# A change to a kernel

A Trainium2 kernel in raw Bass. Each change is traced through the code before it is run; then its result is given, and at the end why.

## The inputs

From the reference program:

~~~python
kernel_name = 'mk_adj_preln_d1_adj_r2_3d62bc'
_drawn_inputs = setup_inputs
def setup_inputs(seed: int=0):
    np.random.seed(seed)
    _w = jnp.asarray
    def _rec_inputs():
        import jax
        import jax.numpy as jnp
        _gk = jax.random.key(seed)
        x = 7.22e-05 + 1 * jax.random.normal(jax.random.fold_in(_gk, 1), (64, 128, 128), jnp.float32)
        _a = jax.random.bernoulli(jax.random.fold_in(_gk, 2), 0.03125, (64, 128, 128))
        _a = jnp.logical_or(_a, jnp.swapaxes(_a, -1, -2))
        _a = jnp.logical_or(_a, jnp.eye(128, dtype=bool))
        _af = _a.astype(jnp.float32)
        adj = _af
        _nm = jnp.ones((64, 128), dtype=bool)
        nodemask = jnp.where(_nm, 1.0, 0.0).astype(jnp.float32)
        return (x, adj, nodemask)
    x, adj, nodemask = _rec_inputs()
    def _L0_gnn_setup():
        import jax, jax.numpy as jnp
        import numpy as np
        B, N, D, C, L = (64, 256, 128, 128, 5)
        EDGE_P = 0.02
        def _gru_cell(m, h, w_ih, w_hh, b_ih, b_hh):
            gi = m @ w_ih.T + b_ih
            gh = h @ w_hh.T + b_hh
            i_r, i_z, i_n = jnp.split(gi, 3, axis=-1)
            h_r, h_z, h_n = jnp.split(gh, 3, axis=-1)
            r = jax.nn.sigmoid(i_r + h_r)
            z = jax.nn.sigmoid(i_z + h_z)
            n = jnp.tanh(i_n + r * h_n)
            return (1.0 - z) * n + z * h
        key = jax.random.key(seed)
        ks = jax.random.split(key, 8)
        x = jax.random.normal(ks[0], (B, N, D), dtype=jnp.float32)
        adj = (jax.random.uniform(ks[1], (B, N, N)) < EDGE_P).astype(jnp.float32)
        mask = jnp.ones((B, N), dtype=jnp.float32)
        s = 1.0 / np.sqrt(C).astype(np.float32)
        weight = jax.random.uniform(ks[2], (L, C, C), minval=-s, maxval=s, dtype=jnp.float32)
        w_ih = jax.random.uniform(ks[3], (3 * C, C), minval=-s, maxval=s, dtype=jnp.float32)
        w_hh = jax.random.uniform(ks[4], (3 * C, C), minval=-s, maxval=s, dtype=jnp.float32)
        b_ih = jax.random.uniform(ks[5], (3 * C,), minval=-s, maxval=s, dtype=jnp.float32)
        b_hh = jax.random.uniform(ks[6], (3 * C,), minval=-s, maxval=s, dtype=jnp.float32)
        return dict(x=x, adj=adj, mask=mask, weight=weight, w_ih=w_ih, w_hh=w_hh, b_ih=b_ih, b_hh=b_hh)
    _L0_gnn_all = _L0_gnn_setup()
    _L0_gnn_in = {k: v for k, v in _L0_gnn_all.items() if k in ('weight', 'w_ih', 'w_hh', 'b_ih', 'b_hh')}
    del _L0_gnn_all
    return {'x': x, 'adj': adj, 'nodemask': nodemask, 'L0_gnn_weight': _L0_gnn_in['weight'], 'L0_gnn_w_ih': _L0_gnn_in['w_ih'], 'L0_gnn_w_hh': _L0_gnn_in['w_hh'], 'L0_gnn_b_ih': _L0_gnn_in['b_ih'], 'L0_gnn_b_hh': _L0_gnn_in['b_hh']}
def setup_inputs(seed=0):
    import zlib
    import numpy as np
    out = dict(_drawn_inputs(seed))
    spreads = {}
    factors = {}
    for name, (base, spread) in spreads.items():
        noise = np.random.default_rng([zlib.crc32(name.encode()), seed]).standard_normal(out[name].shape)
        drawn = base * np.exp(spread * noise) if base else spread * noise
        out[name] = jnp.asarray(drawn.astype(out[name].dtype))
    for name, factor in factors.items():
        out[name] = (out[name] * factor).astype(out[name].dtype)
    return out
~~~

## The kernel

This version passes the check below. Lines that stand in the diff are not repeated here, as marked.

~~~python
from contextlib import ExitStack
import concourse.bass as bass
from concourse import mybir
ALU = mybir.AluOpType
# ... lines 5 to 16 stand in the diff
    B, L = x.shape[0], weight_t.shape[1]
    GROUPS = B // GRAPHS
    WAVES = GROUPS // SLOTS
    ITEMS = L * SLOTS
    V = 2 * GATES * P
    KEPT = (L - 1) * SLOTS
    assert x.shape[1] == P and x.shape[2] == P and GROUPS % SLOTS == 0 and L >= 3 and WAVES >= 2
    x_g = x.rearrange("(g b) n d -> g n b d", b=GRAPHS)
    adj_g = adj.rearrange("(g b) i j -> g i b j", b=GRAPHS)
    out_g = out.rearrange("(g b) n d -> g n b d", b=GRAPHS)
    with ExitStack() as ctx:
        def sb(name, shape, dt=F32):
            return ctx.enter_context(nc.sbuf_tensor(name, shape, dt))
        def bank(name):
            return ctx.enter_context(nc.psum_tensor(name, [P, COLS], F32))
        def sem(name):
            return ctx.enter_context(nc.semaphore(name))
        wt = sb("wt", [P, L, P])
        wih = sb("wih", [P, GATES * P])
        whh = sb("whh", [P, GATES * P])
        whh_hl = sb("whh_hl", [P, V], F32R)
        v_all = sb("v_all", [P, L * V], F32R)
        v_cur = sb("v_cur", [P, V], F32R)
        bih = sb("bih", [P, GATES])
        bhh = sb("bhh", [P, GATES])
# ... lines 42 to 70 stand in the diff
        res_loaded = [sem(f"res_loaded{s}") for s in range(SLOTS)]
        stored = [sem(f"stored{s}") for s in range(SLOTS)]
        zeroed, ident_ready, bias_ready = sem("zeroed"), sem("ident_ready"), sem("bias_ready")
        whh_hi_ready, whh_lo_ready = sem("whh_hi_ready"), sem("whh_lo_ready")
        v_done, v_hi_ready, v_lo_ready = sem("v_done"), sem("v_hi_ready"), sem("v_lo_ready")
        t_done, agg_done = sem("t_done"), sem("agg_done")
        r_done, z_done, hn_done, in_done = sem("r_done"), sem("z_done"), sem("hn_done"), sem("in_done")
        nat_hi_ready, nat_lo_ready = sem("nat_hi_ready"), sem("nat_lo_ready")
        agg_hi_ready, agg_lo_ready = sem("agg_hi_ready"), sem("agg_lo_ready")
        r_ready, z_ready, n_ready = sem("r_ready"), sem("z_ready"), sem("n_ready")
        rhn_ready, pre_n_ready = sem("rhn_ready"), sem("pre_n_ready")
        diff_ready, zdiff_ready, h_ready = sem("diff_ready"), sem("zdiff_ready"), sem("h_ready")
# ... lines 83 to 90 stand in the diff
        def v_part(layer, part):
            return v_all[:, layer * V + part * V // 2:layer * V + (part + 1) * V // 2]
        def graphs(t):
            return t.rearrange("p (b c) -> p b c", b=GRAPHS)
        def item(w, layer, s):
            return w * ITEMS + layer * SLOTS + s
        def kept_before(kind, s):
            return s > 0 if kind == FIRST else kind == MIDDLE or s == 0
        def kept(w, layer, s):
            return w * KEPT + layer * SLOTS + s
        def layers(eng, body):
            def rest(w, after):
                with eng.Fori(1, L - 1) as layer:
                    body(MIDDLE, w, layer, True, True)
                body(LAST, w, L - 1, True, after)
            body(FIRST, 0, 0, False, True)
            with eng.Fori(0, WAVES - 1) as w:
# ... lines 108 to 118 stand in the diff
                return w, s + ahead
            if kind == LAST and after and 0 <= s + ahead - SLOTS < SLOTS:
                return w + 1, s + ahead - SLOTS
            return None
        def takes_x(kind, s, after):
            return (kind == FIRST and s < SLOTS - 1) or (kind == LAST and s == SLOTS - 1 and after)
        block = ctx.enter_context(nc.Block())
        @block.sync
        def _(sp):
            def load(w, s):
                g = w * SLOTS + s
                sp.dma_start(x_in[s][:, :, :], x_g[g]).then_inc(x_loaded[s], DMA)
                sp.dma_start(graphs(adj_in[s][:, :]), adj_g[g]).then_inc(adj_loaded[s], DMA)
            def wave(w, before, after):
                for s in range(SLOTS):
                    g = w * SLOTS + s
                    if before:
                        sp.wait_ge(y_ready, (w - 1) * SLOTS + s + 1)
                    sp.wait_ge(x_loaded[s], (w + 1) * DMA)
# ... lines 138 to 144 stand in the diff
                for s in range(SLOTS):
                    sp.wait_ge(y_ready, w * SLOTS + s + 1)
                    sp.dma_start(out_g[w * SLOTS + s], y[s][:, :, :]).then_inc(stored[s], DMA)
            for s in range(SLOTS):
                load(0, s)
            wave(0, False, True)
            with sp.Fori(1, WAVES - 1) as w:
                wave(w, True, True)
            wave(WAVES - 1, True, False)
            for s in range(SLOTS):
                sp.wait_ge(stored[s], WAVES * DMA)
        @block.tensor
        def _(pe):
            def aggregate(k, s):
                pe.wait_ge(nat_lo_ready, k + 1)
                for b in range(GRAPHS):
                    for part, nat in enumerate((nat_hi[s % 2], nat_lo[s % 2])):
                        last = nc.tensor.matmul(graph(ps_agg, b), graph(nat, b), graph(edges[s], b),
                                                start=(part == 0), stop=(part == 1))
                last.then_inc(agg_done, 1)
            def product(ps, gate, w_hl, hi, lo, start, stop):
                hi_cols, lo_cols = (slice(at, at + P) for at in (gate * P, (GATES + gate) * P))
                nc.tensor.matmul(ps[:, :], w_hl[:, hi_cols], hi[:, :], start=start, stop=False)
                nc.tensor.matmul(ps[:, :], w_hl[:, lo_cols], hi[:, :], start=False, stop=False)
                return nc.tensor.matmul(ps[:, :], w_hl[:, hi_cols], lo[:, :], start=False, stop=stop)
            def output(w, s, k_last):
                pe.wait_ge(h_ready, k_last + 1)
                if not (isinstance(w, int) and w == 0 and s == 0):
                    pe.wait_ge(y_ready, w * SLOTS + s)
                for b in range(GRAPHS):
                    last = nc.tensor.transpose(graph(ps_out, b), graph(hT[s], b), ident[:, :])
                last.then_inc(out_done, 1)
            def body(kind, w, layer, before, after):
                for s in range(SLOTS):
                    k = item(w, layer, s)
                    nxt = (s + 1) % SLOTS
                    has_next = after or s < SLOTS - 1
                    if has_next:
                        if takes_x(kind, s, after):
                            gw, gs = entering(kind, w, s, after, 1)
                            pe.wait_ge(h0_ready, gw * SLOTS + gs + 1)
                        src = h0[nxt % 2] if takes_x(kind, s, after) else hT[nxt]
                        if not takes_x(kind, s, after):
# ... lines 188 to 194 stand in the diff
                    if kind == FIRST:
                        pe.wait_ge(h0T_lo_ready, w * SLOTS + s + 1)
                        if not before and s == 0:
                            pe.wait_ge(whh_lo_ready, 1)
                            pe.wait_ge(v_lo_ready, L)
                    else:
                        pe.wait_ge(h_lo_ready, kept(w, layer - 1, s + 1))
                    if before or s >= 2:
                        pe.wait_ge(r_ready, k - 1)
                    product(ps_r[s % 2], 0, whh_hl, hT_hi[s], hT_lo[s], True, False)
                    if before or s >= 1:
                        pe.wait_ge(z_ready, k)
                    product(ps_z, 1, whh_hl, hT_hi[s], hT_lo[s], True, False)
# ... lines 208 to 216 stand in the diff
                            pe.wait_ge(edges_ready, gw * SLOTS + gs + 1)
                        pe.wait_ge(agg_lo_ready, k + 1)
                        aggregate(k + 1, nxt)
                    else:
                        pe.wait_ge(agg_lo_ready, k + 1)
                    if s == 0:
                        pe.wait_ge(v_cur_ready, w * L + layer + 1)
                    ah, al = agg_hi[s % 2], agg_lo[s % 2]
                    product(ps_r[s % 2], 0, v_cur, ah, al, False, True).then_inc(r_done, 1)
                    product(ps_z, 1, v_cur, ah, al, False, True).then_inc(z_done, 1)
# ... lines 227 to 263 stand in the diff
                if free:
                    act.wait_ge(in_done, k - 1)
                nc.scalar.copy(agg_hi[s % 2][:, :], ps_agg[:, :]).then_inc(agg_hi_ready, 1)
            def tanh(k, s, free):
                act.wait_ge(pre_n_ready, k + 1)
                if free:
                    act.wait_ge(h_ready, k - 1)
                nc.scalar.activation(n_sb[s % 2][:, :], t_sb[s % 2][:, :], ACT.Tanh,
                                     bias=bih[:, 2:3]).then_inc(n_ready, 1)
            def body(kind, w, layer, before, after):
                for s in range(SLOTS):
                    k = item(w, layer, s)
                    nxt, prv = (s + 1) % SLOTS, (s - 1) % SLOTS
# ... lines 277 to 287 stand in the diff
                    if group:
                        relu(*group)
                    if has_next:
                        agg_high(k + 1, nxt, has_prev)
                    act.wait_ge(r_done, k + 1)
                    if before or s >= 2:
                        act.wait_ge(rhn_ready, k - 1)
                    nc.scalar.activation(r_sb[s % 2][:, :], ps_r[s % 2][:, :], ACT.Sigmoid,
                                         bias=bsum[:, 0:1]).then_inc(r_ready, 1)
                    act.wait_ge(z_done, k + 1)
                    if before or s >= 2:
                        act.wait_ge(zdiff_ready, k - 1)
                    nc.scalar.activation(z_sb[s % 2][:, :], ps_z[:, :], ACT.Sigmoid,
                                         bias=bsum[:, 1:2]).then_inc(z_ready, 1)
                    if has_prev and kept_before(kind, s):
                        act.wait_ge(h_ready, k)
                        nc.scalar.copy(hT_hi[prv][:, :], hT[prv][:, :]).then_inc(h_hi_ready, 1)
            act.dma_start(wih[:, :], w_ih_t).then_inc(wih_loaded, DMA)
            act.dma_start(wt[:, :, :], weight_t).then_inc(w_loaded, DMA)
# ... lines 307 to 322 stand in the diff
        def _(dve):
            def edge_matrix(w, s):
                dve.wait_ge(adj_loaded[s], (w + 1) * DMA)
                if not (isinstance(w, int) and w == 0):
                    dve.wait_ge(agg_done, item(w - 1, L - 1, s) + 1)
                nc.vector.tensor_scalar(edges[s][:, :], adj_in[s][:, :], 0.0, None,
                                        ALU.not_equal).then_inc(edges_ready, 1)
            def statistics(w, s):
                g = w * SLOTS + s
                dve.wait_ge(x_loaded[s], (w + 1) * DMA)
                for b in range(GRAPHS):
# ... lines 334 to 344 stand in the diff
                nc.vector.tensor_tensor(var_sum[:, :], var_sum[:, :], spread[:, :], ALU.add).then_inc(mean_ready, 1)
# ... lines 346 to 370 stand in the diff
                    dve.wait_ge(in_done, k - 1)
                nc.vector.tensor_tensor(agg_lo[s % 2][:, :], ps_agg[:, :], agg_hi[s % 2][:, :].bitcast(F32),
                                        ALU.subtract).then_inc(agg_lo_ready, 1)
            def pre_n(k, s):
                dve.wait_ge(in_done, k + 1)
                dve.wait_ge(rhn_ready, k + 1)
                nc.vector.tensor_tensor(t_sb[s % 2][:, :], ps_in[:, :], t_sb[s % 2][:, :],
                                        ALU.add).then_inc(pre_n_ready, 1)
            def zdiff(k, s):
                dve.wait_ge(diff_ready, k + 1)
                dve.wait_ge(z_ready, k + 1)
                nc.vector.tensor_tensor(d_sb[s % 2][:, :], z_sb[s % 2][:, :], d_sb[s % 2][:, :],
                                        ALU.mult).then_inc(zdiff_ready, 1)
            def output(w, s):
                g = w * SLOTS + s
                dve.wait_ge(out_done, g + 1)
                dve.wait_ge(res_loaded[s], (w + 1) * 2 * DMA)
                if not (isinstance(w, int) and w == 0):
                    dve.wait_ge(stored[s], w * DMA)
                for b in range(GRAPHS):
                    last = nc.vector.scalar_tensor_tensor(out=y[s][:, b, :], in0=graph(ps_out, b),
                                                          scalar=mask_s[s][:, b:b + 1], in1=x_res[s][:, b, :],
                                                          op0=ALU.mult, op1=ALU.add)
                last.then_inc(y_ready, 1)
            def body(kind, w, layer, before, after):
                for s in range(SLOTS):
                    k = item(w, layer, s)
                    nxt, prv = (s + 1) % SLOTS, (s - 1) % SLOTS
                    has_prev, has_next = before or s > 0, after or s < SLOTS - 1
                    if has_prev:
                        pre_n(k - 1, prv)
                    if s == 0:
                        if not before:
# ... lines 404 to 420 stand in the diff
                    if has_prev:
                        zdiff(k - 1, prv)
                    if has_next:
                        agg_low(k + 1, nxt, has_prev)
                    dve.wait_ge(r_ready, k + 1)
                    dve.wait_ge(hn_done, k + 1)
                    if before or s >= 2:
                        dve.wait_ge(n_ready, k - 1)
# ... lines 429 to 493 stand in the diff
    import concourse.bacc as bacc
    from concourse.bass_utils import run_bass_kernel_spmd
    lay = np.ascontiguousarray
    x, adj, nodemask = np.asarray(x), np.asarray(adj), np.asarray(nodemask)
    weight, w_ih, w_hh = np.asarray(L0_gnn_weight), np.asarray(L0_gnn_w_ih), np.asarray(L0_gnn_w_hh)
    b_ih, b_hh = np.asarray(L0_gnn_b_ih), np.asarray(L0_gnn_b_hh)
    arrays = {
        "x": lay(x),
        "adj": lay(adj),
        "mask": lay(nodemask.reshape(-1, GRAPHS, P).transpose(0, 2, 1)),
        "weight_t": lay(weight.transpose(2, 0, 1)),
        "w_ih_t": lay(w_ih.T),
        "w_hh_t": lay(w_hh.T),
        "b_ih": lay(b_ih.reshape(GATES, P).T),
        "b_hh": lay(b_hh.reshape(GATES, P).T),
    }
    nc = bacc.Bacc("TRN2", target_bir_lowering=False, num_devices=1)
    args = [nc.dram_tensor(f"in_{n}", a.shape, mybir.dt.from_np(a.dtype), kind="ExternalInput").ap()
            for n, a in arrays.items()]
    out = nc.dram_tensor("out", x.shape, F32, kind="ExternalOutput").ap()
    gnn_kernel(nc, *args, out)
    r = run_bass_kernel_spmd(nc, [{f"in_{n}": a for n, a in arrays.items()}], core_ids=[0])
    return r.results[0]["out"]
~~~

## The check

Each version is built for the chip and then run in the instruction-level simulator with its race detector on. The run must end, and the outputs must be finite and agree with the reference within bounds. A version can fail by a data race, a semaphore race, a deadlock, NaN or inf, wrong values, a read of memory that it has not written, or a refusal by the build. The simulator fills memory that was never written with NaN and refuses most reads of bytes that still belong to an earlier tile.

## Change 1, to the kernel above

~~~diff
--- before.py
+++ after.py
@@ -5,12 +5,14 @@
 ACT = mybir.ActivationFunctionType
 F32 = mybir.dt.float32
 F32R = mybir.dt.float32r
+F16 = mybir.dt.float16
 P = 128
 GRAPHS = 4
 COLS = GRAPHS * P
 SLOTS = 4
 GATES = 3
 EPS = 1e-5
+NAT_SCALE = 2.0 ** 11
 DMA = 16
 FIRST, MIDDLE, LAST = range(3)
 def gnn_kernel(nc, x, adj, mask, weight_t, w_ih_t, w_hh_t, b_ih, b_hh, out):
@@ -42,29 +44,31 @@
         bsum = sb("bsum", [P, GATES])
         ident = sb("ident", [P, P])
         minus_half = sb("minus_half", [P, GRAPHS])
+        table_in, table_out = sb("table_in", [P, 1]), sb("table_out", [P, 1])
         x_in = [sb(f"x_in{s}", [P, GRAPHS, P]) for s in range(SLOTS)]
         x_res = [sb(f"x_res{s}", [P, GRAPHS, P]) for s in range(SLOTS)]
         mask_s = [sb(f"mask{s}", [P, GRAPHS]) for s in range(SLOTS)]
         adj_in = [sb(f"adj_in{s}", [P, COLS]) for s in range(SLOTS)]
-        edges = [sb(f"edges{s}", [P, COLS], F32R) for s in range(SLOTS)]
+        edges = [sb(f"edges{s}", [P, COLS], F16) for s in range(SLOTS)]
         hT = [sb(f"hT{s}", [P, COLS]) for s in range(SLOTS)]
         hT_hi = [sb(f"hT_hi{s}", [P, COLS], F32R) for s in range(SLOTS)]
         hT_lo = [sb(f"hT_lo{s}", [P, COLS], F32R) for s in range(SLOTS)]
         y = [sb(f"y{s}", [P, GRAPHS, P]) for s in range(SLOTS)]
         def pair(name, dt=F32):
             return [sb(f"{name}{i}", [P, COLS], dt) for i in range(2)]
-        nat_hi, nat_lo = pair("nat_hi", F32R), pair("nat_lo", F32R)
+        nat_hi, nat_lo = pair("nat_hi", F16), pair("nat_lo", F16)
         agg_hi, agg_lo = pair("agg_hi", F32R), pair("agg_lo", F32R)
         r_sb, z_sb, t_sb, n_sb, d_sb = pair("r"), pair("z"), pair("t"), pair("n"), pair("d")
-        normed, h0 = pair("normed"), pair("h0")
+        h0 = pair("h0")
+        centred = [sb(f"centred{s}", [P, GRAPHS, P]) for s in range(SLOTS)]
+        mean = [sb(f"mean{s}", [P, GRAPHS]) for s in range(SLOTS)]
+        rstd = [sb(f"rstd{s}", [P, GRAPHS]) for s in range(SLOTS)]
         stats = sb("stats", [P, GRAPHS, 6])
-        mean, spread, var_sum = (sb(name, [P, GRAPHS]) for name in ("mean", "spread", "var_sum"))
-        var_eps = sb("var_eps", [P, GRAPHS])
-        rstd = sb("rstd", [P, GRAPHS])
+        spread, var_sum, var_eps = (sb(name, [P, GRAPHS]) for name in ("spread", "var_sum", "var_eps"))
         ps_t, ps_agg, ps_out = bank("ps_t"), bank("ps_agg"), bank("ps_out")
         ps_r = [bank("ps_r0"), bank("ps_r1")]
         ps_z, ps_hn, ps_in = bank("ps_z"), bank("ps_hn"), bank("ps_in")
-        ps_v = [ps_r[0], ps_r[1], ps_z, ps_hn, ps_in]
+        ps_v = [ps_in, ps_hn, ps_z, ps_r[1], ps_out]
         w_loaded, wih_loaded, whh_loaded, b_loaded = sem("w_loaded"), sem("wih_loaded"), sem("whh_loaded"), sem("b_loaded")
         x_loaded = [sem(f"x_loaded{s}") for s in range(SLOTS)]
         adj_loaded = [sem(f"adj_loaded{s}") for s in range(SLOTS)]
@@ -83,8 +87,8 @@
         h_hi_ready, h_lo_ready = sem("h_hi_ready"), sem("h_lo_ready")
         v_cur_ready = sem("v_cur_ready")
         stats_ready, mean_ready, var_ready, rstd_ready = sem("stats_ready"), sem("mean_ready"), sem("var_ready"), sem("rstd_ready")
-        normed_ready, h0_ready, edges_ready = sem("normed_ready"), sem("h0_ready"), sem("edges_ready")
-        h0T_ready, h0T_hi_ready, h0T_lo_ready = sem("h0T_ready"), sem("h0T_hi_ready"), sem("h0T_lo_ready")
+        centred_ready, h0_ready, edges_ready = sem("centred_ready"), sem("h0_ready"), sem("edges_ready")
+        h0T_hi_ready, h0T_lo_ready = sem("h0T_hi_ready"), sem("h0T_lo_ready")
         out_done, y_ready = sem("out_done"), sem("y_ready")
         def graph(t, b):
             return t[:, b * P:(b + 1) * P]
@@ -108,11 +112,11 @@
                 rest(w, True)
                 body(FIRST, w + 1, 0, True, True)
             rest(WAVES - 1, False)
-        def finished(kind, w, s):
-            if kind == LAST and s >= 2:
-                return w, s - 2
-            if kind == FIRST and s < 2 and not (isinstance(w, int) and w == 0):
-                return w - 1, s + 2
+        def finished(kind, w, s, ago):
+            if kind == LAST and s >= ago:
+                return w, s - ago
+            if kind == FIRST and s < ago and not (isinstance(w, int) and w == 0):
+                return w - 1, s + SLOTS - ago
             return None
         def entering(kind, w, s, after, ahead):
             if kind == FIRST and s + ahead < SLOTS:
@@ -138,7 +142,7 @@
                     sp.dma_start(x_res[s][:, :, :], x_in[s][:, :, :]).then_inc(res_loaded[s], DMA)
                     sp.dma_start(mask_s[s][:, :], mask[g]).then_inc(res_loaded[s], DMA)
                     if after:
-                        sp.wait_ge(normed_ready, w * SLOTS + s + 1)
+                        sp.wait_ge(centred_ready, w * SLOTS + s + 1)
                         sp.wait_ge(edges_ready, w * SLOTS + s + 1)
                         sp.wait_ge(res_loaded[s], (w + 1) * 2 * DMA)
                         load(w + 1, s)
@@ -188,7 +192,7 @@
                             pe.wait_ge(h_ready, k - SLOTS + 2)
                         pe.wait_ge(nat_lo_ready, k + 1)
                         if kind == FIRST:
-                            pe.wait_ge(h0T_lo_ready, w * SLOTS + s + 1)
+                            pe.wait_ge(h0T_hi_ready, w * SLOTS + s + 1)
                         for b in range(GRAPHS):
                             last = nc.tensor.transpose(graph(ps_t, b), graph(src, b), ident[:, :])
                         last.then_inc(t_done, 1)
@@ -208,9 +212,6 @@
                     if before or s >= 1:
                         pe.wait_ge(rhn_ready, k)
                     product(ps_hn, 2, whh_hl, hT_hi[s], hT_lo[s], True, True).then_inc(hn_done, 1)
-                    group = finished(kind, w, s)
-                    if group:
-                        output(*group, k - 2)
                     if has_next:
                         if takes_x(kind, s, after):
                             gw, gs = entering(kind, w, s, after, 1)
@@ -227,37 +228,48 @@
                     if before or s >= 1:
                         pe.wait_ge(pre_n_ready, k)
                     product(ps_in, 2, v_cur, ah, al, True, True).then_inc(in_done, 1)
+                    group = finished(kind, w, s, 2)
+                    if group:
+                        output(*group, k - 2)
+            def v_product(layer):
+                nc.tensor.matmul(ps_v[layer][:, 0:GATES * P], wt[:, layer, :], wih[:, :],
+                                 start=True, stop=True).then_inc(v_done, 1)
             pe.wait_ge(w_loaded, DMA)
             pe.wait_ge(wih_loaded, DMA)
-            for layer in range(L):
-                nc.tensor.matmul(ps_v[layer][:, 0:GATES * P], wt[:, layer, :], wih[:, :],
-                                 start=True, stop=True).then_inc(v_done, 1)
+            v_product(0)
             pe.wait_ge(ident_ready, 1)
             pe.wait_ge(h0_ready, 1)
             for b in range(GRAPHS):
                 last = nc.tensor.transpose(graph(ps_t, b), graph(h0[0], b), ident[:, :])
             last.then_inc(t_done, 1)
+            for layer in range(1, L - 1):
+                v_product(layer)
             pe.wait_ge(edges_ready, 1)
             aggregate(0, 0)
+            v_product(L - 1)
             layers(pe, body)
             for s in (SLOTS - 2, SLOTS - 1):
                 output(WAVES - 1, s, item(WAVES - 1, L - 1, s))
         @block.scalar
         def _(act):
             def relu(w, s):
-                act.wait_ge(normed_ready, w * SLOTS + s + 1)
+                g = w * SLOTS + s
+                act.wait_ge(rstd_ready, g + 1)
+                act.wait_ge(centred_ready, g + 1)
                 if not (isinstance(w, int) and w == 0 and s < 2):
-                    act.wait_ge(h0T_lo_ready, w * SLOTS + s - 1)
-                nc.scalar.activation(h0[s % 2][:, :], normed[s % 2][:, :], ACT.Relu).then_inc(h0_ready, 1)
-            def split_h0(w, k, s, free):
-                act.wait_ge(h0_ready, w * SLOTS + s + 1)
-                if free:
-                    act.wait_ge(agg_done, k - 1)
-                nc.scalar.copy(nat_hi[s % 2][:, :], h0[s % 2][:, :]).then_inc(nat_hi_ready, 1)
+                    act.wait_ge(h0T_hi_ready, g - 1)
+                    act.wait_ge(nat_lo_ready, item(w, 0, s) - 1 if s >= 2 else item(w - 1, 0, s + 2) + 1)
+                for b in range(GRAPHS):
+                    last = nc.scalar.activation(graph(h0[s % 2], b), centred[s][:, b, :], ACT.Relu,
+                                                scale=rstd[s][:, b:b + 1])
+                last.then_inc(h0_ready, 1)
+            def nat_high(k, s, src):
+                nc.scalar.mul(nat_hi[s % 2][:, :], src[:, :], NAT_SCALE).then_inc(nat_hi_ready, 1)
+            def take_h0(w, k, s):
                 act.wait_ge(t_done, k + 1)
                 if not (isinstance(w, int) and w == 0):
                     act.wait_ge(out_done, (w - 1) * SLOTS + s + 1)
-                nc.scalar.copy(hT[s][:, :], ps_t[:, :]).then_inc(h0T_ready, 1)
+                nc.scalar.copy(hT[s][:, :], ps_t[:, :])
                 nc.scalar.copy(hT_hi[s][:, :], ps_t[:, :]).then_inc(h0T_hi_ready, 1)
             def agg_high(k, s, free):
                 act.wait_ge(agg_done, k + 1)
@@ -277,11 +289,14 @@
                     has_prev, has_next = before or s > 0, after or s < SLOTS - 1
                     if has_next and takes_x(kind, s, after):
                         gw, gs = entering(kind, w, s, after, 1)
-                        split_h0(gw, k + 1, gs, has_prev)
+                        act.wait_ge(h0_ready, gw * SLOTS + gs + 1)
+                        act.wait_ge(agg_done, k)
+                        nat_high(k + 1, gs, h0[gs % 2])
+                        take_h0(gw, k + 1, gs)
                     elif has_next:
                         act.wait_ge(t_done, k + 2)
                         act.wait_ge(agg_done, k)
-                        nc.scalar.copy(nat_hi[nxt % 2][:, :], ps_t[:, :]).then_inc(nat_hi_ready, 1)
+                        nat_high(k + 1, nxt, ps_t)
                     if has_prev:
                         tanh(k - 1, prv, before or s >= 3)
                     group = entering(kind, w, s, after, 2)
@@ -307,16 +322,24 @@
             act.dma_start(whh[:, :], w_hh_t).then_inc(whh_loaded, DMA)
             act.dma_start(bih[:, :], b_ih).then_inc(b_loaded, DMA)
             act.dma_start(bhh[:, :], b_hh).then_inc(b_loaded, DMA)
+            act.wait_ge(zeroed, 1)
+            nc.scalar.activation(table_out[:, :], table_in[:, :], ACT.Sigmoid)
+            def v_high(layer):
+                act.wait_ge(v_done, layer + 1)
+                nc.scalar.mul(v_part(layer, 0), ps_v[layer][:, 0:GATES * P], 1 / NAT_SCALE).then_inc(v_hi_ready, 1)
+            relu(0, 0)
+            act.wait_ge(h0_ready, 1)
+            nat_high(0, 0, h0[0])
             act.wait_ge(whh_loaded, DMA)
             nc.scalar.copy(whh_hl[:, 0:V // 2], whh[:, :]).then_inc(whh_hi_ready, 1)
-            for layer in range(L):
-                act.wait_ge(v_done, layer + 1)
-                nc.scalar.copy(v_part(layer, 0), ps_v[layer][:, 0:GATES * P]).then_inc(v_hi_ready, 1)
+            v_high(0)
+            take_h0(0, 0, 0)
+            for layer in range(1, L - 1):
+                v_high(layer)
+            agg_high(0, 0, False)
+            v_high(L - 1)
+            relu(0, 1)
             act.wait_ge(bias_ready, 1)
-            relu(0, 0)
-            relu(0, 1)
-            split_h0(0, 0, 0, False)
-            agg_high(0, 0, False)
             layers(act, body)
             tanh(WAVES * ITEMS - 1, SLOTS - 1, True)
         @block.vector
@@ -334,11 +357,11 @@
                     last = nc.vector.bn_stats(stats[:, b, :], x_in[s][:, b, :])
                 last.then_inc(stats_ready, 1)
                 dve.wait_ge(stats_ready, g + 1)
-                nc.vector.tensor_tensor(mean[:, :], stats[:, :, 1], stats[:, :, 4], ALU.add)
+                nc.vector.tensor_tensor(mean[s][:, :], stats[:, :, 1], stats[:, :, 4], ALU.add)
                 nc.vector.tensor_tensor(spread[:, :], stats[:, :, 1], stats[:, :, 4], ALU.subtract)
                 nc.vector.tensor_tensor(var_sum[:, :], stats[:, :, 2], stats[:, :, 5], ALU.add).then_inc(mean_ready, 1)
                 dve.wait_ge(mean_ready, 3 * g + 1)
-                nc.vector.tensor_scalar(mean[:, :], mean[:, :], 0.5, None, ALU.mult)
+                nc.vector.tensor_scalar(mean[s][:, :], mean[s][:, :], 0.5, None, ALU.mult)
                 nc.vector.scalar_tensor_tensor(out=spread[:, :], in0=spread[:, :], scalar=P / 4, in1=spread[:, :],
                                                op0=ALU.mult, op1=ALU.mult).then_inc(mean_ready, 1)
                 dve.wait_ge(mean_ready, 3 * g + 2)
@@ -346,25 +369,11 @@
                 dve.wait_ge(mean_ready, 3 * g + 3)
                 nc.vector.tensor_scalar(var_eps[:, :], var_sum[:, :], 1.0 / P, EPS, ALU.mult,
                                         ALU.add).then_inc(var_ready, 1)
-            def normalise(w, s):
-                g = w * SLOTS + s
-                dve.wait_ge(rstd_ready, g + 1)
-                if not (isinstance(w, int) and w == 0 and s < 2):
-                    dve.wait_ge(h0_ready, g - 1)
-                for b in range(GRAPHS):
-                    last = nc.vector.tensor_scalar(graph(normed[s % 2], b), x_in[s][:, b, :],
-                                                   mean[:, b:b + 1], rstd[:, b:b + 1],
-                                                   ALU.subtract, ALU.mult)
-                last.then_inc(normed_ready, 1)
-            def split_h0(w, k, s, free):
+            def nat_low(k, s, src):
                 dve.wait_ge(nat_hi_ready, k + 1)
-                if free:
-                    dve.wait_ge(agg_done, k - 1)
-                nc.vector.tensor_tensor(nat_lo[s % 2][:, :], h0[s % 2][:, :], nat_hi[s % 2][:, :].bitcast(F32),
-                                        ALU.subtract).then_inc(nat_lo_ready, 1)
-                dve.wait_ge(h0T_hi_ready, w * SLOTS + s + 1)
-                nc.vector.tensor_tensor(hT_lo[s][:, :], ps_t[:, :], hT_hi[s][:, :].bitcast(F32),
-                                        ALU.subtract).then_inc(h0T_lo_ready, 1)
+                nc.vector.scalar_tensor_tensor(out=nat_lo[s % 2][:, :], in0=src[:, :], scalar=NAT_SCALE,
+                                               in1=nat_hi[s % 2][:, :], op0=ALU.mult,
+                                               op1=ALU.subtract).then_inc(nat_lo_ready, 1)
             def agg_low(k, s, free):
                 dve.wait_ge(agg_hi_ready, k + 1)
                 if free:
@@ -404,17 +413,13 @@
                             dve.wait_ge(v_lo_ready, L)
                         nc.vector.tensor_copy(v_cur[:, :], v_all[:, bass.ds(layer * V, V)]).then_inc(v_cur_ready, 1)
                     if has_next and takes_x(kind, s, after):
-                        gw, gs = entering(kind, w, s, after, 1)
-                        split_h0(gw, k + 1, gs, has_prev)
+                        nat_low(k + 1, nxt, h0[nxt % 2])
                     elif has_next:
-                        dve.wait_ge(nat_hi_ready, k + 2)
-                        dve.wait_ge(agg_done, k)
-                        nc.vector.tensor_tensor(nat_lo[nxt % 2][:, :], ps_t[:, :], nat_hi[nxt % 2][:, :].bitcast(F32),
-                                                ALU.subtract).then_inc(nat_lo_ready, 1)
-                    group = finished(kind, w, s)
+                        nat_low(k + 1, nxt, ps_t)
+                    group = finished(kind, w, s, 3)
                     if group:
                         output(*group)
-                    for ahead, job in ((2, edge_matrix), (3, normalise), (4, statistics)):
+                    for ahead, job in ((2, edge_matrix), (4, statistics)):
                         group = entering(kind, w, s, after, ahead)
                         if group:
                             job(*group)
@@ -429,65 +434,86 @@
                     nc.vector.scalar_tensor_tensor(out=t_sb[s % 2][:, :], in0=ps_hn[:, :], scalar=bhh[:, 2:3],
                                                    in1=r_sb[s % 2][:, :], op0=ALU.add,
                                                    op1=ALU.mult).then_inc(rhn_ready, 1)
+            def v_low(layer):
+                dve.wait_ge(v_hi_ready, layer + 1)
+                nc.vector.scalar_tensor_tensor(out=v_part(layer, 1), in0=ps_v[layer][:, 0:GATES * P],
+                                               scalar=1 / NAT_SCALE, in1=v_part(layer, 0).bitcast(F32),
+                                               op0=ALU.mult, op1=ALU.subtract).then_inc(v_lo_ready, 1)
             statistics(0, 0)
-            normalise(0, 0)
             edge_matrix(0, 0)
-            dve.wait_ge(b_loaded, 2 * DMA)
-            nc.vector.tensor_tensor(bsum[:, :], bih[:, :], bhh[:, :], ALU.add).then_inc(bias_ready, 1)
+            statistics(0, 1)
+            nat_low(0, 0, h0[0])
             dve.wait_ge(whh_hi_ready, 1)
             nc.vector.tensor_tensor(whh_hl[:, V // 2:V], whh[:, :], whh_hl[:, 0:V // 2].bitcast(F32),
                                     ALU.subtract).then_inc(whh_lo_ready, 1)
-            for layer in range(L):
-                dve.wait_ge(v_hi_ready, layer + 1)
-                nc.vector.tensor_tensor(v_part(layer, 1), ps_v[layer][:, 0:GATES * P],
-                                        v_part(layer, 0).bitcast(F32), ALU.subtract).then_inc(v_lo_ready, 1)
-            statistics(0, 1)
-            normalise(0, 1)
+            for layer in range(L - 1):
+                v_low(layer)
+            agg_low(0, 0, False)
+            v_low(L - 1)
+            dve.wait_ge(b_loaded, 2 * DMA)
+            nc.vector.tensor_tensor(bsum[:, :], bih[:, :], bhh[:, :], ALU.add).then_inc(bias_ready, 1)
             edge_matrix(0, 1)
-            split_h0(0, 0, 0, False)
             statistics(0, 2)
-            normalise(0, 2)
-            agg_low(0, 0, False)
             statistics(0, 3)
             layers(dve, body)
             pre_n(WAVES * ITEMS - 1, SLOTS - 1)
+            output(WAVES - 1, SLOTS - 3)
             output(WAVES - 1, SLOTS - 2)
             zdiff(WAVES * ITEMS - 1, SLOTS - 1)
             output(WAVES - 1, SLOTS - 1)
         @block.gpsimd
         def _(pool):
-            def reciprocal_root(g):
+            def centre(w, s):
+                g = w * SLOTS + s
                 pool.wait_ge(var_ready, g + 1)
-                nc.gpsimd.tensor_tensor(rstd[:, :], var_eps[:, :], minus_half[:, :], ALU.pow).then_inc(rstd_ready, 1)
-            def update(k, s):
+                nc.gpsimd.tensor_tensor(rstd[s][:, :], var_eps[:, :], minus_half[:, :], ALU.pow).then_inc(rstd_ready, 1)
+                nc.gpsimd.tensor_tensor(centred[s][:, :, :], x_in[s][:, :, :],
+                                        mean[s][:, :].unsqueeze(2).to_broadcast([P, GRAPHS, P]),
+                                        ALU.subtract).then_inc(centred_ready, 1)
+            def difference(k, s):
                 pool.wait_ge(n_ready, k + 1)
                 nc.gpsimd.tensor_tensor(d_sb[s % 2][:, :], hT[s][:, :], n_sb[s % 2][:, :],
                                         ALU.subtract).then_inc(diff_ready, 1)
+            def update(k, s):
                 pool.wait_ge(zdiff_ready, k + 1)
                 nc.gpsimd.tensor_tensor(hT[s][:, :], n_sb[s % 2][:, :], d_sb[s % 2][:, :],
                                         ALU.add).then_inc(h_ready, 1)
+            def low(s):
+                return nc.gpsimd.tensor_tensor(hT_lo[s][:, :], hT[s][:, :], hT_hi[s][:, :].bitcast(F32), ALU.subtract)
+            def take_h0(w, s):
+                pool.wait_ge(h0T_hi_ready, w * SLOTS + s + 1)
+                low(s).then_inc(h0T_lo_ready, 1)
             def body(kind, w, layer, before, after):
                 for s in range(SLOTS):
                     k = item(w, layer, s)
                     prv = (s - 1) % SLOTS
-                    if before or s > 0:
+                    has_prev = before or s > 0
+                    if has_prev:
+                        difference(k - 1, prv)
+                    if takes_x(kind, s, after):
+                        take_h0(*entering(kind, w, s, after, 1))
+                    if has_prev:
                         update(k - 1, prv)
                     group = entering(kind, w, s, after, 4)
                     if group:
-                        reciprocal_root(group[0] * SLOTS + group[1])
-                    if (before or s > 0) and kept_before(kind, s):
+                        centre(*group)
+                    if has_prev and kept_before(kind, s):
                         pool.wait_ge(h_hi_ready, kept(w, layer, s))
-                        nc.gpsimd.tensor_tensor(hT_lo[prv][:, :], hT[prv][:, :], hT_hi[prv][:, :].bitcast(F32),
-                                                ALU.subtract).then_inc(h_lo_ready, 1)
+                        low(prv).then_inc(h_lo_ready, 1)
+            nc.gpsimd.memset(table_in[:, :], 0.0).then_inc(zeroed, 1)
             nc.gpsimd.memset(ident[:, :], 0.0).then_inc(zeroed, 1)
-            pool.wait_ge(zeroed, 1)
+            pool.wait_ge(zeroed, 2)
             nc.gpsimd.affine_select(out=ident[:, :], in_=ident[:, :], compare_op=ALU.not_equal, fill=1.0, base=0,
                                     pattern=[[-1, P]], channel_multiplier=1).then_inc(ident_ready, 1)
             nc.gpsimd.memset(minus_half[:, :], -0.5).then_inc(zeroed, 1)
-            pool.wait_ge(zeroed, 2)
-            for g in range(SLOTS):
-                reciprocal_root(g)
+            pool.wait_ge(zeroed, 3)
+            centre(0, 0)
+            centre(0, 1)
+            take_h0(0, 0)
+            centre(0, 2)
+            centre(0, 3)
             layers(pool, body)
+            difference(WAVES * ITEMS - 1, SLOTS - 1)
             update(WAVES * ITEMS - 1, SLOTS - 1)
 def kernel(x, adj, nodemask, L0_gnn_weight, L0_gnn_w_ih, L0_gnn_w_hh, L0_gnn_b_ih, L0_gnn_b_hh):
     import numpy as np
~~~

### Trace

1. Hunks in order.
 - Constants: `F16`, `NAT_SCALE = 2.0 ** 11`.
 - Buffers: `table_in/out` added; `edges`, `nat_hi`, `nat_lo` become fp16; `normed` goes; `centred`, `mean`, `rstd` become one per slot; `spread`, `var_sum`, `var_eps` stay single.
 - Banks: `ps_v` becomes `[ps_in, ps_hn, ps_z, ps_r[1], ps_out]`.
 - Semaphores: `normed_ready` becomes `centred_ready`; `h0T_ready` goes.
 - `finished` gains `ago`.
 - Sync: the reload of `x_in` waits on `centred_ready`.
 - PE: the next transpose waits on `h0T_hi_ready`; `output` moves to the item's end; the V products are spread through the prologue.
 - ACT: `relu` reads `centred` with scale `rstd`; `nat_high`, `take_h0`, `v_high`; a Sigmoid on `table_in`.
 - DVE: `normalise` and `split_h0` go; `nat_low`, `v_low`; new prologue order.
 - Pool: `centre`, `difference`, `take_h0`; `zeroed` counts shift.

2. Scaling. `nat_hi` holds fp16 of 2048·h. h0 is a normalised row, about 5 at most, giving about 10240, below fp16's 65504. `nat_low` computes `src * NAT_SCALE - nat_hi`. `ps_agg` then carries 2048·agg, and both `v_high` and `v_low` scale V by 1/2048, so `ps_r`, `ps_z` and `ps_in` return to true scale. Edges 0 and 1 are exact in fp16. Both matmul operands of `aggregate` are fp16. Values are sound.

3. Operands. `nat_low` and `v_low` take one PSUM input (`ps_t` or `ps_v`) and one from SBUF, within the one-PSUM-input rule of the Trainium skill's PSUM page. The Pool operands `var_eps`, `x_in`, `mean`, `hT`, `hT_hi` are all SBUF. The `relu` scale is a `[P,1]` slice of `rstd[s]`. fp16 and F32R outputs go to SBUF only.

4. `table_in` is written by the first Pool memset, which gives `zeroed` 1. ACT waits `act.wait_ge(zeroed, 1)` before reading it. The `ident` memset gives 2, waited by `pool.wait_ge(zeroed, 2)`; `minus_half` gives 3, waited by 3 before `centre(0, 0)`. The counts match.

5. V banks. `v_product(0)` writes `ps_in`; 1 to 3 write `ps_hn`, `ps_z`, `ps_r[1]`; 4 writes `ps_out`. `v_low(layer)` waits `v_hi_ready`, so the DVE read follows the ACT read. The first gate product follows `pe.wait_ge(v_lo_ready, L)`. The banks close there.

6. Prologue deadlock? ACT `relu(0,0)` needs `rstd_ready` 1 and `centred_ready` 1, from `centre(0,0)`, which needs `var_ready` 1 from `statistics(0,0)`. PE transposes after `h0_ready` 1 give `t_done` 1, which frees `take_h0(0,0,0)`. `aggregate(0,0)` needs `nat_lo_ready` 1; DVE reaches `nat_low(0,0)` after `statistics(0,1)`, which needs only a load. `centre(0,1)` needs `var_ready` 2, given before that. Pool `take_h0(0,0)` waits `h0T_hi_ready` 1, from ACT. `relu(0,1)` needs `centred_ready` 2. No cycle here.

7. `ps_t`. The old DVE read of `ps_t` for `hT_lo` is gone; Pool subtracts `hT_hi` from `hT` instead. The readers left for an x group are the two ACT copies, and `h0T_hi_ready` sits on the second; ScalarE is strict FIFO by the Trainium skill's TensorE page, so the `hT` copy lies before it. The next transpose waits for that count. The `ps_t` readers of `nat_low(k + 1, nxt, ps_t)` are covered by `pe.wait_ge(nat_lo_ready, k + 1)`.

8. Per-slot buffers. `mean[s]` is rewritten by `statistics(w+1,s)` after `x_loaded[s]`, whose reload waits `sp.wait_ge(centred_ready, w * SLOTS + s + 1)`. That count follows Pool's read of `mean[s]`. So `mean` and `x_in` close.

9. The block removed from DVE took waits with it: `normalise` began with `dve.wait_ge(rstd_ready, g + 1)`. What else did that wait order? `var_eps` is still one buffer. DVE writes it with `nc.vector.tensor_scalar(var_eps[:, :], var_sum[:, :], ...).then_inc(var_ready, 1)`. Pool reads it in `nc.gpsimd.tensor_tensor(rstd[s][:, :], var_eps[:, :], minus_half[:, :], ALU.pow)`. In the old prologue, `statistics(0,0)` was followed by `normalise(0,0)`, so the write for g=1 came after `rstd_ready` 1, hence after the read for g=0. In the old loop, `normalise` at ahead 3 ran before `statistics` at ahead 4, giving the same guard.

10. Does the new `statistics` carry such a wait? Its body is fully printed across the kernel text and two hunks: waits on `x_loaded[s]`, `stats_ready` g+1, and `mean_ready` 3g+1, 3g+2, 3g+3. The last two semaphores are DVE's own, and the first is Sync's. None depends on Pool.

11. Hand run of the prologue.
 - DVE `statistics(0,0)` writes `var_eps` and sets `var_ready` 1.
 - DVE `edge_matrix(0,0)` waits only `adj_loaded[0]` 16.
 - DVE `statistics(0,1)` waits `x_loaded[1]` 16, `stats_ready` 2, `mean_ready` 4, 5, 6, then writes `var_eps` again and sets `var_ready` 2.
 - Pool `centre(0,0)` waits `var_ready` 1 and reads `var_eps`.
 
 Could another path order the read for g=0 before the write for g=1? The first DVE wait that depends on Pool's root is in `nat_low(0,0)`, on `nat_hi_ready` 1, through `relu(0,0)`. It stands after `statistics(0,1)`. Sync's initial loads wait for nothing from Pool. So nothing orders that read with that write. If Pool is late with its memsets and `affine_select`, it even takes the variance of g=1 for g=0.

12. The same at g=2 and g=3. `statistics(0,2)` and `statistics(0,3)` stand next to each other on DVE, with no wait on `rstd_ready` between. Pool meanwhile runs `take_h0(0,0)` before `centre(0,2)`. The write for g=3 against Pool's read for g=2 is unordered again, and so is the write for g=2 against the read for g=1: `nat_low` covers only `rstd_ready` 1, and the later DVE waits, `agg_low` among them, rest on the first group's chain.

13. In the loop, `statistics` at ahead 4 precedes `zdiff(k - 1, prv)`, whose `diff_ready` wait comes too late to cover the preceding item's `centre`, which Pool runs after its `update`. The gap is therefore not confined to the prologue.

14. Weighing. Numbers, banks, per-slot buffers and the traced prologue waits hold. The single `var_eps` lost its only guard when `normalise` left DVE: a Pool read and the next DVE write of the same SBUF bytes have no order, on every schedule, starting with groups 0 and 1. Wrong variances are possible but depend on timing; the missing order does not. The forecast is a data race on `var_eps`, reported before any comparison of values.

Verdict before the run: it fails with a data race (chance of passing: 4 in 100).

### Result

The version failed with a data race.

~~~text
RaceCondition: Single-core race (core 0)
WRITE(var_eps) without proper synchronization with prior op READ(var_eps) which is Pool instruction #10, but this WRITE is only synchronized with Pool instructions through #4.
Prior Instruction I-2811 :  PL TensorTensor wait:S[var_ready]>=1 out=[dt.float32@rstd0_set:[[4, 128], [1, 4]]] in=[dt.float32@var_eps_set:[[4, 128], [1, 4]], dt.float32@minus_half_set:[[4, 128], [1, 4]]] op=AluOpType.pow  update:S[rstd_ready]++1
Current Instruction I-2091 : DVE TensorScalarPtr wait:S[mean_ready]>=6 out=[dt.float32@var_eps_set:[[4, 128], [1, 4]]] in=[dt.float32@var_sum_set:[[4, 128], [1, 4]], 0.0078125, 0.00001] op0=AluOpType.mult reverse0=False op1=AluOpType.add reverse1=False apply_transpose=False is_tensor_scalar_addr=False is_scalar_tensor_tensor=False is_tensor_tensor_scan=False negate_second_output=False  update:S[var_ready]++1
~~~

## Trying a fix

Steps 9 to 11 already found this. The WRITE, DVE I-2091 under mean_ready>=6, is group 1's variance; the READ, Pool #10, is group 0's root into rstd0 under var_ready>=1. DVE is synchronized with Pool only through #4. One var_eps per slot, like mean and rstd, separates them.

~~~diff
--- before.py
+++ after.py
@@ -65,5 +65,6 @@
         rstd = [sb(f"rstd{s}", [P, GRAPHS]) for s in range(SLOTS)]
         stats = sb("stats", [P, GRAPHS, 6])
-        spread, var_sum, var_eps = (sb(name, [P, GRAPHS]) for name in ("spread", "var_sum", "var_eps"))
+        spread, var_sum = (sb(name, [P, GRAPHS]) for name in ("spread", "var_sum"))
+        var_eps = [sb(f"var_eps{s}", [P, GRAPHS]) for s in range(SLOTS)]
         ps_t, ps_agg, ps_out = bank("ps_t"), bank("ps_agg"), bank("ps_out")
         ps_r = [bank("ps_r0"), bank("ps_r1")]
@@ -368,5 +369,5 @@
                 nc.vector.tensor_tensor(var_sum[:, :], var_sum[:, :], spread[:, :], ALU.add).then_inc(mean_ready, 1)
                 dve.wait_ge(mean_ready, 3 * g + 3)
-                nc.vector.tensor_scalar(var_eps[:, :], var_sum[:, :], 1.0 / P, EPS, ALU.mult,
+                nc.vector.tensor_scalar(var_eps[s][:, :], var_sum[:, :], 1.0 / P, EPS, ALU.mult,
                                         ALU.add).then_inc(var_ready, 1)
             def nat_low(k, s, src):
@@ -467,5 +468,5 @@
                 g = w * SLOTS + s
                 pool.wait_ge(var_ready, g + 1)
-                nc.gpsimd.tensor_tensor(rstd[s][:, :], var_eps[:, :], minus_half[:, :], ALU.pow).then_inc(rstd_ready, 1)
+                nc.gpsimd.tensor_tensor(rstd[s][:, :], var_eps[s][:, :], minus_half[:, :], ALU.pow).then_inc(rstd_ready, 1)
                 nc.gpsimd.tensor_tensor(centred[s][:, :, :], x_in[s][:, :, :],
                                         mean[s][:, :].unsqueeze(2).to_broadcast([P, GRAPHS, P]),
~~~

Groups 0 to 3 now write separate buffers. A slot's next write follows x_loaded, whose reload waits for centred_ready, issued on Pool after the root's read; mean[s] rests on the same chain. No wait or count is added, so no new deadlock arises, and three more buffers of 16 bytes per partition are small. The remaining risk is a second fault behind the first, in the reordered loop or the fp16 path. Chance of passing: 82 in 100.

The patched version passed the check.

The pass confirms that one `var_eps` per slot cures the fault: the program, not the check, has changed, though the patched version was not run on a chip. The three hunks work only together. The patch adds no wait, so DVE may still run ahead of Pool, and it gives up only three small buffers. The pass does not show by which path a slot's next write is ordered; that rests on the code.

## Why change 1 failed

The rule comes from the race detector's message: a write on one engine has to be ordered after another engine's earlier read of the same bytes. Before the change, the `rstd_ready` wait in `normalise` supplied that order for the single `var_eps`.

A chip is exposed too: the Trainium skill's page "Trainium Architecture — The Big Picture" says that engines run in parallel unless a semaphore stands between them. If Pool is late, group 0 gets group 1's variance (not run).

The trace in hindsight. The forecast was right, for the real cause. Steps 9 to 11 decided it: the wait lost with `normalise`, and the hand run that reaches the very pair in the message.

Step 10 is false as worded: "None depends on Pool". From the second wave on, `x_loaded[s]` rests on Sync's `centred_ready` wait, as step 8 itself says. That orders a write only after reads of earlier waves, not after the read for the group just before it within a wave, so the finding stands.

Step 3 is too broad in one place: `nat_low(0, 0, h0[0])` and `nat_low(k + 1, nxt, h0[nxt % 2])` take both inputs from SBUF and none from PSUM. That also keeps the rule of at most one PSUM input.

Steps 12 and 13 name further unordered pairs on `var_eps` (groups 1 to 3, and the loop). The run stopped at the first, so these were not reported. The patched version has none of them, since each slot has its own buffer. For the simulator, the pass also bears out the conclusions of steps 2 to 8.

To carry over. When a block is moved from one engine to another, list the waits that leave with it and, for each buffer, in one copy or several, find what now orders the next write of the same bytes after the other engine's read.
